# A change to a kernel

A Trainium2 kernel in raw Bass. Each change is traced through the code before it is run; then its result is given, and at the end why.

## The inputs

From the reference program:

~~~python
kernel_name = 'mk_prb_d1_jaxref_r4_513f70'
~~~

The reference program's inputs, by name, type and shape:

~~~text
L0_attn_x: float32 [1, 2048, 512]
L0_attn_slope_rate: float32 [16, 1, 1]
L0_attn_W_qkvu: float32 [2048, 512]
L0_attn_W_out: float32 [512, 512]
L0_ffn_w_router: float32 [512]
L0_ffn_wq: float32 [512, 2048]
L0_ffn_bq: float32 [2048]
L0_ffn_wk: float32 [512, 1024]
L0_ffn_bk: float32 [1024]
L0_ffn_wv: float32 [512, 1024]
L0_ffn_bv: float32 [1024]
L0_ffn_wo: float32 [2048, 512]
L0_ffn_w_gate: float32 [512, 2048]
L0_ffn_w_up: float32 [512, 2048]
L0_ffn_w_down: float32 [2048, 512]
L0_ffn_ln1_w: float32 [512]
L0_ffn_ln2_w: float32 [512]
~~~

## The kernel

This version passes the check below. Parts that the changes do not touch are left out, as marked.

~~~python
import math
import concourse.bass as bass
from concourse import mybir
from contextlib import ExitStack
P = 128
N_TOK, DM = 2048, 512
NH, DH = 16, 32
NK = DM // P
GROUP = 256
G = N_TOK // GROUP
CH = GROUP // P
N_TILES = N_TOK // P
SEL = N_TOK // 8
NS = SEL // P
FH, FKV, FD = 16, 8, 128
NPROJ = 8
PER_SLOT = NPROJ // CH
XT_AHEAD = 4
NX, NXN, NXR, NUO = 4, 4, 3, 3
KB = 1024
def build(nc, x, xT, WT, WoT, s_hid, s_head, w_router, wq, bq, wk, bk, wv, bv, wo, w_gate, w_up,
          w_down, ln1, ln2, rope, scores, ln_all, xn_all, uo_all, out):
    f32, f32r, bf16, i32 = mybir.dt.float32, mybir.dt.float32r, mybir.dt.bfloat16, mybir.dt.int32
    ALU, ACT = mybir.AluOpType, mybir.ActivationFunctionType
    V, S, T, Q = nc.vector, nc.scalar, nc.tensor, nc.gpsimd
    x_t = x.rearrange("(n p) d -> n p d", p=P)
    xT_t = xT.rearrange("(n p) d -> n p d", p=P)
    xn_t = xn_all.rearrange("(n p) d -> n p d", p=P)
    out_t = out.rearrange("(n p) d -> n p d", p=P)
# ... lines 30 to 33 left out
    with ctx:
        start_of_sbuf, end_of_sbuf = nc.sbuf_base + 31 & ~31, nc.sbuf_usable_end
        def at(name, kb, shape, dt=f32):
            offset = start_of_sbuf + int(kb * KB)
            size = math.prod(shape[1:]) * (2 if dt == bf16 else 4)
            assert offset + size <= end_of_sbuf, name
            return nc.alloc_sbuf_tensor_at(name, shape, dt, offset=offset)
        W_SPLIT = {q: tuple(at(f"W{q}{part}", 16 * n + 8 * i, [P, NK, DM], f32r) for i, part in enumerate("hl"))
# ... lines 42 to 46 left out
        KR = at("KR", 64, [P, FKV, SEL])
        x1, delta = (at(n, kb, [P, NS, DM]) for n, kb in (("x1", 64), ("delta", 68)))
        KT, QT, VT, UT = ([at(f"{n}{p}", 80 + 16 * p + 4 * i, [P, CH, DM] if n == "VT" else [P, NK, GROUP]) for p in range(2)]
# ... lines 50 to 53 left out
        QR = [at(f"QR{i}", kb, [P, 4, SEL]) for i, kb in enumerate((112, 158, 96, 104))]
        MTh, MTl = ([at(f"MT{i}{part}", kb, [P, 4, SEL], f32r) for i, kb in enumerate(homes)]
                    for part, homes in (("h", (112, 158, 96, 104)), ("l", (116, 162, 100, 108))))
        VA = [at(f"VA{i}", kb, [P, NS, DM]) for i, kb in enumerate((92, 120))]
        X = [at(f"X{i}", kb, [P, DM]) for i, kb in enumerate((120, 122, 124, 112))]
        XN = [at(f"XN{i}", kb, [P, DM]) for i, kb in enumerate((126, 128, 130, 212))]
        s_bc = at("s_bc", 120, [P, N_TOK])
        one_hot = at("one_hot", 120, [P, N_TILES, SEL], bf16)
        ties = at("ties", 128, [P, N_TOK], bf16)
        XA = at("XA", 132, [P, 2, NK, P])
        MR = at("MR", 154, [P, 2, 2 * P])
        hs = at("hs", 132, [P, NS, DM])
        marks = [at(f"marks{i}", 136 + 4 * i, [P, N_TOK], bf16) for i in range(2)]
        lag, ahead = (at(n, kb, [P, P]) for n, kb in (("lag", 136), ("ahead", 136.5)))
        score_rows = at("score_rows", 136, [N_TILES, P])
        dump = at("dump", 140, [P, DM])
        xsn = at("xsn", 136, [P, NS, DM])
        tab = at("tab", 140, [P, NS * 2 * FD])
        XR = [at(f"XR{i}", kb, [P, DM]) for i, kb in enumerate((140, 142, 190))]
        HTh, HTl = (at(n, kb, [P, NK, SEL], f32r) for n, kb in (("HTh", 144), ("HTl", 148)))
        CS = at("CS", 152, [P, 2, SEL])
        raw_out = at("raw_out", 144, [P, NK, DM])
        uoh, uol = ([at(f"{n}{i}", kb, [P, NK, P], f32r) for i, kb in enumerate(homes)]
                    for n, homes in (("uoh", (154, 132, 186)), ("uol", (156, 134, 188))))
        DEC, A = (at(n, kb, [P, NH, P]) for n, kb in (("DEC", 158), ("A", 166)))
        QD, KD = at("QD", 174, [P, NK, P]), at("KD", 176, [P, DM])
        qdec, sq = (at(n, kb, [P, NK, P]) for n, kb in (("qdec", 178), ("sq", 180)))
        state, state_dec = (at(n, kb, [P, NK, DH]) for n, kb in (("state", 184), ("state_dec", 186)))
        kdec = at("kdec", 182, [P, DM])
        uo = at("uo", 190, [P, 2, NK, P])
        park_l, park_h = (at(n, kb, [P, 2, NK, P], f32r) for n, kb in (("park_l", 190), ("park_h", 116)))
        sq_sum = at("sq_sum", 194.5, [P, P])
        SM, PR, PN = (at(n, kb, [P, 2, 3 * P]) for n, kb in (("SM", 166), ("PR", 169), ("PN", 172)))
        PT = at("PT", 175, [P, 2, 3 * P])
# ... lines 88 to 104 left out
        def col(n):
            taken[0] += n
            assert taken[0] <= 340
            return small[:, taken[0] - n:taken[0]]
        def cols2(n):
            return col(2 * n).rearrange("p (a b) -> p a b", a=2)
        mv, var_eps, gain, shift, ms_all, r_all = col(2 * N_TILES), *(col(N_TILES) for _ in range(5))
# ... lines 112 to 116 left out
        score_all, n_ge, n_gt, n_eq, rank, chosen, place, before = (col(N_TILES) for _ in range(8))
# ... lines 118 to 120 left out
        def wide(w):
            return lambda i: w.rearrange("(k p) n -> p k n", p=P)[:, :, i * DM:(i + 1) * DM]
        def tall(w):
            return lambda i: w.rearrange("(h p) n -> p h n", p=P)[:, 4 * i:4 * i + 4, :]
        source = {"K": wide(wk), "V": wide(wv), "Q": wide(wq), "O": tall(wo), "G": wide(w_gate), "U": wide(w_up),
                  "D": tall(w_down)}
        order = ["K0", "V0", "Q0", "V1", "Q1", "K1", "Q2", "O0", "Q3", "O1", "O2", "O3",
                 "G0", "U0", "G1", "U1", "D0", "G2", "U2", "D1", "G3", "U3", "D2", "D3"]
        block_of = {k: n for n, k in enumerate(order)}
        def halves(b):
            return whi[b % 3], wlo[b % 3]
        units = [("K0", 0), ("V0", 0), ("K0", 1), ("V0", 1), ("Q0", 0), ("V1", 0), ("Q0", 1), ("V1", 1)]
        units += [(k, p) for k in ("Q1", "K1", "Q2", "Q3") for p in range(2)]
        in_chunks = 8
        unit_of_step = {1: 8, 2: 9, 3: 10, 4: 11, 5: 12, 6: 13, 8: 14, 9: 15}
        PT_AT, PV_AT, WO_AT = 2, 3, 4
        STEPS = FH + WO_AT
        late_outs, last_outs = (10, 11, 12), (13, 14, 15)
        out_steps = [0, 2, 4, 5, 7, 10, 11, 12, 13, 14]
        out_at = {h: n for n, h in enumerate(out_steps)}
        bank_jobs = [("unit", u) for u in range(in_chunks)]
        for h in range(STEPS):
            bank_jobs += [("unit", unit_of_step[h])] if h in unit_of_step else []
            bank_jobs += [("out", out_at[h])] if h in out_at else []
        bank_jobs += [("out", N) for N in late_outs]
        def job_bank(kind, n):
            if kind == "out" and n in last_outs:
                return (B[4], B[5], B[0])[n - last_outs[0]]
            return B[2 + bank_jobs.index((kind, n)) % 2]
        def unit_needed(h):
            kv = h // (FH // FKV)
            return max(units.index((f"Q{h // 4}", h % 4 // 2)), units.index((f"K{kv // 4}", kv % 4 // 2))) + 1
        def unit_dst(u):
            k, p = units[u]
            i = int(k[1])
            if k[0] == "V":
                return VA[i][:, p, :]
            return QR[i][:, 2 * p:2 * p + 2, :] if k[0] == "Q" else KR[:, 4 * i + 2 * p:4 * i + 2 * p + 2, :]
        def value_bias(h):
            return bqkv[:, FKV + FH + h // (FH // FKV):FKV + FH + h // (FH // FKV) + 1]
        def kq_count(u):
            return sum(units[n][0][0] != "V" for n in range(u + 1))
        def value_count(u):
            return u + 1 - kq_count(u)
        hi_after = {2: "O0", 4: "Q3", 6: "O1", 8: "O2", 9: "O3", 12: "G0"}
        load_at = {0: "Q3", 1: "O1", 3: "O2", 5: "O3", 7: "G0", 9: "U0", 10: "G1", 13: "U1", 19: "D0"}
        def ln_tiles(N):
            return [M for M in (2 * N + 7, 2 * N + 8) if NXN <= M < N_TILES]
        RANK, CHOOSE, INDEX, HIDDEN = 6, 10, 11, 12
        def ranked(N, position):
            return 4 * (N - RANK) + position if RANK <= N < RANK + N_TILES // 4 else None
        psum = ctx.enter_context(nc.psum_tensor("banks", [P, 8, 512], f32))
        B = [psum[:, n, :] for n in (0, 7, 1, 2, 4, 3, 6, 5)]
# ... lines 174 to 176 left out
        def rms_bank(N):
            return pick_bank if N in (N_TILES - 3, N_TILES - 2) else out_bank
        def sum_of(j):
            return sums[:, j, :]
        def column_of(h):
            return (h % 4 + h // 4) % 4
        def by_row(h):
            return NK * (h % 4) + h // 4
        def xt_bank(M):
            return B[6] if M == 1 else turn_bank
        def proj_bank(tile):
            return B[{2: 0, 3: 1, 4: 4, 5: 7}.get(tile, 2 + tile % 2)]
        def tiles4(ap):
            return ap.rearrange("p (k m) -> p k m", k=4)
        def chunk(tiles, N):
            return tiles[N // CH % 2][:, :, N % CH * P:(N % CH + 1) * P]
        def sems(names):
            return [ctx.enter_context(nc.semaphore(n)) for n in names.split()]
        class Chain:
            def __init__(self, eng, done):
                self.eng, self.done, self.n = eng, done, 0
            def link(self, ins):
                self.n += 1
                ins.then_inc(self.done, 1)
                self.eng.wait_ge(self.done, self.n)
        x_in, xn_out = sems("x_in_0 x_in_1 x_in_2 x_in_3"), sems("xn_out_0 xn_out_1 xn_out_2 xn_out_3")
        ln_out, xt_sub, xt_ok = sems("ln_out_0 ln_out_1 ln_out_2 ln_out_3"), *sems("xt_sub xt_ok")
        xa_in, uo_out = (sems(f"{n}_even {n}_odd") for n in ("xa_in", "uo_out"))
        xr_in, stored, raw_in, ur_in = (sems(f"{n}_0 {n}_1 {n}_2") for n in ("xr_in", "stored", "raw_in", "ur_in"))
        shead_in, shid_in, wr_in, sbc_in, score_out = sems("shead_in shid_in wr_in sbc_in score_out")
        part_in, out_w_in = sems("part_in out_w_in")
        w_raw_k, w_raw_q = sems("w_k_0 w_k_1 w_k_2 w_k_3"), sems("w_q_0 w_q_1 w_q_2 w_q_3")
        w_raw = dict(zip("VU", sems("w_raw_v w_raw_u")))
        picked, scattered, base_out, sums_in = sems("picked scattered base_out sums_in")
        consts, iota_ok, masks_ok, tok_ok, lag_ok = sems("consts iota_ok masks_ok tok_ok lag_ok")
        decays_ok, dec_ok, causal_ok = sems("decays_ok dec_ok causal_ok")
        k_w_hi, k_w_lo, q_w_hi, q_w_lo, v_w_hi, v_w_lo = sems("k_w_hi k_w_lo q_w_hi q_w_lo v_w_hi v_w_lo")
        u_w_hi, u_w_lo, o_w_hi, o_w_lo = sems("u_w_hi u_w_lo o_w_hi o_w_lo")
        var_ok, rstd_ok, xn_ok, score_ok, gains_ok = sems("var_ok rstd_ok xn_ok score_ok gains_ok")
        xt_ps, xt_hi, xt_lo, proj_ps, proj_sb = sems("xt_ps xt_hi xt_lo proj_ps proj_sb")
        q_dec, kt_ps, k_dec = sems("q_dec kt_ps k_dec")
        s_ps, masked, inter_ps, kv_ps, pv_ps = sems("s_ps masked inter_ps kv_ps pv_ps")
        state_dk, state_ok, uo_ok, sq_ok, sum_sq, rms_ps, ms_ok, r_ok = sems(
            "state_dk state_ok uo_ok sq_ok sum_sq rms_ps ms_ok r_ok")
        uo_hi, uo_lo, out_ps, base_ok, final_ok = sems("uo_hi uo_lo out_ps base_ok final_ok")
        turned_ps, turned_ok, compared, tied, counted = sems("turned_ps turned_ok compared tied counted")
        rank_ok, cnt_ps, oh_ok, idx_ps, idx_ok, pick_read = sems("rank_ok cnt_ps oh_ok idx_ps idx_ok pick_read")
        dve_chain, pool_chain, state_zero = sems("dve_chain pool_chain state_zero")
        fw_hi, fw_lo = sems("fw_hi fw_lo")
        var_s_ok, r_s_ok, hs_ok, ht_ps, tab_ps = sems("var_s_ok r_s_ok hs_ok ht_ps tab_ps")
        cs_ok, ht_hi, ht_lo, sel_ok = sems("cs_ok ht_hi ht_lo sel_ok")
        unit_ps, unit_b, rope_ok, value_ok = sems("unit_ps unit_b rope_ok value_ok")
        sc_ps, sm_ok, exp_ok, pn_ok, pt_ps, pt_ok = sems("sc_ps sm_ok exp_ok pn_ok pt_ps pt_ok")
        sum_ok, ot_ps, ot_hi, ot_lo, wo_ps = sems("sum_ok ot_ps ot_hi ot_lo wo_ps")
        gate_exp, gate_ok = sems("gate_exp gate_ok")
        ao_ok, g_ps, u_ps, sg_ok, mt_ok, mt_hi, mt_lo = sems("ao_ok g_ps u_ps sg_ok mt_ok mt_hi mt_lo")
        down_ps, delta_ok = sems("down_ps delta_ok")
        def last_use(b):
            if b < 3:
                return proj_ps, NPROJ * (G - 1) + 2 * (b + 2)
            k, i = order[b - 3][0], int(order[b - 3][1])
            if k in "KVQ":
                return unit_ps, units.index((f"{k}{i}", 1)) + 1
            return {"O": (wo_ps, 4 * i + 4), "G": (g_ps, 2 * i + 2), "U": (u_ps, 2 * i + 2),
                    "D": (down_ps, i + 1)}[k]
        def proj_tiles(N):
            group = N // CH + 1
            return [NPROJ * group + PER_SLOT * (N % CH) + i for i in range(PER_SLOT)] if group < G else []
        def unit_at(N, position):
            return 4 * (N - (N_TILES - CH)) + position if N >= N_TILES - CH else None
# ... lines 247 to 249 left out
        def _(sp):
            def load_x(M):
                if M >= NX:
                    sp.wait_ge(xn_ok, M - NX + 1)
                sp.dma_start(X[M % NX][:], x_t[M]).then_inc(x_in[M % NX], 16)
            def store_xn(M):
                sp.wait_ge(xn_ok, M + 1)
                sp.dma_start(xn_t[M], XN[M % NXN][:]).then_inc(xn_out[M % NXN], 16)
            def store_ln(M):
                sp.wait_ge(rstd_ok, M + 1)
                sp.dma_start(ln_all[M].rearrange("(p t) -> p t", t=2), mv[:, M, :]).then_inc(ln_out[M % NXN], 16)
            def load_turned(M):
                if M >= NXN + 2:
                    sp.wait_ge(xt_lo, M - 1)
                sp.dma_start(XA[:, M % 2].rearrange("p k t -> p (k t)"), xT_t[M]).then_inc(xa_in[M % 2], 16)
                sp.wait_ge(ln_out[M % NXN], 16 * (M // NXN))
                sp.dma_start(MR[:, M % 2, :], ln_all[M].partition_broadcast(P)).then_inc(xa_in[M % 2], 16)
            def store_uo(N):
                sp.wait_ge(uo_lo, N + 1)
                for part, src in enumerate((park_h, park_l)):
                    sp.dma_start(uo_all[N, part], src[:, N % 2].bitcast(f32).rearrange("p k m -> p (k m)"))\
                        .then_inc(uo_out[N % 2], 16)
            def load_uo(N):
                if N == 0:
                    sp.wait_ge(xt_lo, N_TILES)
                elif N == 1:
                    sp.wait_ge(ht_ps, 2), sp.wait_ge(sel_ok, NS)
                elif N == 2:
                    sp.wait_ge(state_ok, N_TILES - 1)
                else:
                    sp.wait_ge(out_ps, N - NUO + 1)
                sp.wait_ge(uo_out[N % 2], 32 * (N // 2 + 1))
                for part, dst in enumerate((uoh, uol)):
                    sp.dma_start(dst[N % NUO][:].bitcast(f32).rearrange("p k m -> p (k m)"), uo_all[N, part])\
                        .then_inc(ur_in[N % NUO], 16)
            def load_x_again(N):
                if N < 2:
                    sp.wait_ge(tab_ps, 1)
                elif N < NXR:
                    for c in range(2):
                        sp.wait_ge(uo_out[c], 32 * N_TILES // 2)
                else:
                    sp.wait_ge(stored[N % NXR], 16 * (N // NXR))
                sp.dma_start(XR[N % NXR][:], x_t[N]).then_inc(xr_in[N % NXR], 16)
            def store(N):
                sp.wait_ge(final_ok, N + 1)
                sp.dma_start(out_t[N], XR[N % NXR][:]).then_inc(stored[N % NXR], 16)
            def store_base(N):
                sp.wait_ge(base_ok, N + 1)
                sp.dma_start(out_t[N], XR[N % NXR][:]).then_inc(base_out, 16)
            def load_sums(N):
                sp.wait_ge(scattered, 16 * NS), sp.wait_ge(base_out, 16 * len(last_outs))
                sp.dma_start(XR[N % NXR][:], out_t[N]).then_inc(sums_in, 16)
            def load_block(b):
                k = order[b]
                if b == 0:
                    sp.wait_ge(idx_ps, 1)
                elif b < 3:
                    sp.wait_ge(proj_ps, NPROJ * (G - 1) + 2)
                else:
                    sp.wait_ge(fw_lo, b - 2)
                sp.dma_start(raw[b % 3][:], source[k[0]](int(k[1]))).then_inc(raw_in[b % 3], 16)
            load_x(0)
            sp.dma_start(shead, s_head.partition_broadcast(P)).then_inc(shead_in, 16)
            load_x(1)
# ... lines 315 to 372 left out
            for h in range(STEPS):
                if h in out_at:
                    n = out_at[h]
                    load_uo(n + NUO)
                    store(n)
                    load_x_again(n + 2)
                    if h == out_steps[-1]:
                        load_x_again(n + 3)
                if h in load_at:
                    load_block(block_of[load_at[h]])
            for b in range(block_of["D0"] + 1, len(order)):
                load_block(b)
                if b == block_of["D0"] + 1:
                    for N in late_outs:
                        store(N)
                    for N in last_outs:
                        load_uo(N)
                        load_x_again(N)
                if b == block_of["D0"] + 3:
                    for N in last_outs:
                        store_base(N)
            for N in last_outs:
                load_sums(N)
            for N in last_outs:
                store(N)
            for c in range(NXR):
                sp.wait_ge(stored[c], 16 * len(range(c, N_TILES, NXR)))
        @block.scalar
        def _(act):
            def first_weights_hi(q, loaded, done, quarters):
                for k in quarters:
                    act.wait_ge(loaded[k], 16)
                    S.activation(W_SPLIT[q][0][:, k, :], raw_w[q][:, k, :], ACT.Copy).then_inc(done, 1)
            def weights_hi(q, high):
                act.wait_ge(w_raw[q], 16)
                for k in range(NK):
                    S.activation(W_SPLIT[q][0][:, k, :], raw_w[q][:, k, :], ACT.Copy).then_inc(high, 1)
            def out_weights_hi():
                act.wait_ge(out_w_in, 16)
                S.activation(Woh[:], raw_out[:], ACT.Copy).then_inc(o_w_hi, 1)
            def xt_high(M):
                if M < NXN:
                    act.wait_ge(xt_ps, M + 1)
                    src = tiles4(xt_bank(M)[:])
                else:
                    act.wait_ge(xt_ok, M - NXN + 1)
                    src = XA[:, M % 2]
                act.wait_ge(proj_ps, NPROJ * max(M // CH - 1, 0))
                S.activation(xTh[:, M // CH % 2, :, M % CH * P:(M % CH + 1) * P], src, ACT.Copy).then_inc(xt_hi, 1)
# ... lines 422 to 440 left out
            def count_marks(n):
                if n is not None:
                    act.wait_ge(compared, n + 1)
                    S.activation(marks[n % 2][:], marks[n % 2][:], ACT.Copy, accum_out=n_ge[:, n:n + 1])\
                        .then_inc(counted, 1)
            def mean_square(N):
                act.wait_ge(rms_ps, N + 1)
                S.activation(ms_all[:, N:N + 1], rms_bank(N)[:, 0:1], ACT.Identity, bias=eps_rms).then_inc(ms_ok, 1)
            def decay_tables(part):
                act.wait_ge(iota_ok, 3), act.wait_ge(lag_ok, 1), act.wait_ge(shead_in, 16)
                if part == 1:
                    act.wait_ge(shid_in, 16)
                    for k in range(NK):
                        S.activation(QD[:, k, :], ahead[:], ACT.Exp, scale=shid[:, k:k + 1])
                    S.activation(bdec, shid, ACT.Exp, scale=-float(P))
                    S.activation(KD[:].rearrange("p (h d) -> p h d", h=NH), shead.unsqueeze(2).to_broadcast([P, NH, DH]),
                                 ACT.Exp, scale=age).then_inc(decays_ok, 1)
                for h in (range(0, 4), range(4, 8), range(8, NH))[part]:
                    ins = S.activation(DEC[:, by_row(h), :], lag[:], ACT.Exp, scale=shead[:, h:h + 1])
                ins.then_inc(decays_ok, 1)
            def block_hi(b):
                act.wait_ge(raw_in[b % 3], 16 * (b // 3 + 1))
                act.wait_ge(*last_use(b))
                S.activation(halves(b)[0][:], raw[b % 3][:], ACT.Copy).then_inc(fw_hi, 1)
            def hidden_high(n):
                act.wait_ge(part_in, 16 * 5)
                for k in range(NK):
                    act.wait_ge(ht_ps, NK // 2 * n + k // 2 + 1)
                    if n and k == 0:
                        act.wait_ge(unit_ps, len(units))
                    ins = S.activation(HTh[:, k, :], B[k // 2][:, (k % 2) * SEL:(k % 2 + 1) * SEL], ACT.Copy,
                                       scale=ln12[:, n, k:k + 1])
                    if k % 2:
                        ins.then_inc(ht_hi, 1)
            def unit_values(u):
                act.wait_ge(unit_ps, u + 1)
                S.activation(unit_dst(u), job_bank("unit", u)[:], ACT.Copy).then_inc(value_ok, 1)
            def uo_high(N):
                act.wait_ge(uo_ok, N + 1)
                if N >= 2:
                    act.wait_ge(uo_out[N % 2], 32 * (N // 2))
                S.activation(park_h[:, N % 2], uo[:, N % 2], ACT.Copy).then_inc(uo_hi, 1)
            def base(N):
                act.wait_ge(xr_in[N % NXR], 16 * (N // NXR + 1)), act.wait_ge(gains_ok, 1)
                S.activation(XR[N % NXR][:], XR[N % NXR][:], ACT.Identity, scale=gain[:, N:N + 1],
                             bias=shift[:, N:N + 1]).then_inc(base_ok, 1)
            def in_position(N, position, tiles):
                u = unit_at(N, position)
                if tiles:
                    evacuate(tiles[position])
                elif u is not None and units[u][0][0] == "V":
                    unit_values(u)
            act.wait_ge(consts, 1)
            S.activation(table_dump[:, 0:1], eps_rms, ACT.Exp)
            decay_tables(0)
            first_weights_hi("K", w_raw_k, k_w_hi, (0, 1))
            xt_high(0)
# ... lines 498 to 504 left out
            for N in slots_of_chunks:
# ... lines 506 to 537 left out
                if N == N_TILES - 1:
                    act.wait_ge(sel_ok, NS)
                    S.activation(gate, sel_score, ACT.Exp, scale=-1.0).then_inc(gate_exp, 1)
                    mean_square(N - 1)
                    block_hi(5)
# ... lines 543 to 549 left out
            def normalised(h):
                act.wait_ge(sum_ok, h + 1)
                if h >= 2:
                    act.wait_ge(pt_ps, h - 1)
                for t, cols in ((0, slice(0, P)), (1, slice(P, 3 * P))):
                    ins = S.activation(PN[:, h % 2, cols], PR[:, h % 2, cols], ACT.Copy, scale=pinv[:, h % 2, t:t + 1])
                ins.then_inc(pn_ok, 1)
            for h in range(STEPS):
# ... lines 558 to 581 left out
                if 0 <= g < FH:
                    act.wait_ge(ot_ps, g + 1)
                    if g >= 2:
                        act.wait_ge(wo_ps, g - 1)
                    S.activation(OTh[:, g % 2, :], B[5][:, 0:SEL], ACT.Identity, bias=value_bias(g)).then_inc(ot_hi, 1)
                if h == FH + 1:
                    block_hi(block_of["U0"])
# ... lines 589 to 618 left out
        def _(dve):
# ... lines 620 to 623 left out
            def ln_stats(M):
                s = M % NX
                dve.wait_ge(x_in[s], 16 * (M // NX + 1))
                ch.link(V.bn_stats(stats[:, s, :], X[s][:]))
                ch.link(V.bn_aggr(mv[:, M, :], stats[:, s, :]))
                V.tensor_scalar(var_eps[:, M:M + 1], mv[:, M, 1:2], 1e-5, None, ALU.add).then_inc(var_ok, 1)
            def ln_norm(M):
                s = M % NX
                dve.wait_ge(rstd_ok, M + 1)
                if M >= NXN:
                    dve.wait_ge(xn_out[M % NXN], 16 * (M // NXN)), dve.wait_ge(score_ok, M - NXN + 1)
                    dve.wait_ge(xt_ps, min(M - NXN + 1, NXN))
                V.tensor_scalar(XN[M % NXN][:], X[s][:], mv[:, M, 0:1], rstd[:, M:M + 1], ALU.subtract,
                                ALU.mult).then_inc(xn_ok, 1)
            def router(M):
                dve.wait_ge(wr_in, 16), dve.wait_ge(xn_ok, M + 1)
                if M:
                    dve.wait_ge(score_ok, M)
                V.tensor_tensor_reduce(out=dump[:], in0=XN[M % NXN][:], in1=wr_b[:], scale=1.0, scalar=0.0, op0=ALU.mult,
                                       op1=ALU.add, accum_out=score_all[:, M:M + 1]).then_inc(score_ok, 1)
            def gains():
                ch.link(V.tensor_tensor(shift, mv[:, :, 0], rstd, ALU.mult))
                V.tensor_scalar(gain, rstd, 1.0, None, ALU.add)
                V.tensor_scalar(shift, shift, -1.0, None, ALU.mult).then_inc(gains_ok, 1)
            def xt_low(M):
                at = slice(M % CH * P, (M % CH + 1) * P)
                dve.wait_ge(xt_hi, M + 1)
                src = tiles4(xt_bank(M)[:]) if M < NXN else XA[:, M % 2]
                V.tensor_tensor(xTl[:, M // CH % 2, :, at], src, xTh[:, M // CH % 2, :, at].bitcast(f32),
                                ALU.subtract).then_inc(xt_lo, 1)
            def turned_norm(M):
                dve.wait_ge(xa_in[M % 2], 32 * ((M - NXN) // 2 + 1))
                both = MR[:, M % 2, :].rearrange("p (m t) -> p m t", t=2)
                V.tensor_tensor(XA[:, M % 2], XA[:, M % 2], both[:, :, 0].unsqueeze(1).to_broadcast([P, NK, P]),
                                ALU.subtract).then_inc(xt_sub, 1)
                dve.wait_ge(xt_sub, M - NXN + 1)
                V.tensor_tensor(XA[:, M % 2], XA[:, M % 2], both[:, :, 1].unsqueeze(1).to_broadcast([P, NK, P]),
                                ALU.mult).then_inc(xt_ok, 1)
            def scores_turned():
                dve.wait_ge(turned_ps, 1)
                V.tensor_copy(score_rows[:], pick_bank[0:N_TILES, 0:P]).then_inc(turned_ok, 1)
            def first_weights_lo(q, high, done, quarters=range(NK)):
                for k in quarters:
                    dve.wait_ge(high, k + 1)
                    V.tensor_tensor(W_SPLIT[q][1][:, k, :], raw_w[q][:, k, :], W_SPLIT[q][0][:, k, :].bitcast(f32),
                                    ALU.subtract).then_inc(done, 1)
# ... lines 670 to 683 left out
            def choose_tokens():
                dve.wait_ge(counted, N_TILES), dve.wait_ge(tied, N_TILES)
                ch.link(V.tensor_tensor(rank, n_ge, n_eq, ALU.add))
                V.tensor_scalar(chosen, rank, float(SEL), None, ALU.is_lt)
                V.tensor_scalar(chosen_b[:], rank, float(SEL), None, ALU.is_lt).then_inc(rank_ok, 1)
            def place_tokens():
                dve.wait_ge(cnt_ps, 1), dve.wait_ge(rank_ok, 1)
                ch.link(V.tensor_copy(n_gt, pick_bank[:, N_TILES:2 * N_TILES]))
                ch.link(V.tensor_tensor_scan(before, n_gt, n_ge, 0.0, ALU.add, ALU.bypass))
                ch.link(V.tensor_tensor(before, before, n_gt, ALU.subtract))
                V.tensor_tensor(place, pick_bank[:, 0:N_TILES], before, ALU.add).then_inc(pick_read, 1)
                ch.link(V.tensor_scalar(n_eq, chosen, -float(N_TOK), float(N_TOK), ALU.mult, ALU.add))
                dve.wait_ge(pick_read, 1)
                ch.link(V.tensor_tensor(place, place, n_eq, ALU.add))
                for n in range(N_TILES):
                    ins = V.tensor_scalar(one_hot[:, n, :], slots[:], place[:, n:n + 1], None, ALU.is_equal)
                ins.then_inc(oh_ok, 1)
            def token_indices():
                dve.wait_ge(idx_ps, 1)
                V.tensor_copy(idx_f, pick_bank[:, 0:2 * NS]).then_inc(pick_read, 1)
                dve.wait_ge(pick_read, 2)
                for t in range(NS):
                    ins = V.scalar_tensor_tensor(out=idx[:, t:t + 1], in0=idx_f[:, 2 * t + 1:2 * t + 2],
                                                 scalar=float(P), in1=idx_f[:, 2 * t:2 * t + 1], op0=ALU.mult,
                                                 op1=ALU.add)
                ins.then_inc(idx_ok, 1)
            def mask(N):
                dve.wait_ge(s_ps, N + 1), dve.wait_ge(pv_ps, N), dve.wait_ge(dec_ok, 1)
                for r in range(4):
                    heads = slice(NK * r, NK * r + NK)
                    V.tensor_tensor(A[:, heads, :], tiles4(score_banks[r][:]), DEC[:, heads, :], ALU.mult)\
                        .then_inc(masked, 1)
            def key_decayed(N):
                dve.wait_ge(kt_ps, N + 1), dve.wait_ge(kv_ps, N)
                V.tensor_tensor(kdec[:], turn_bank[:], KD[:], ALU.mult).then_inc(k_dec, 1)
            def new_state(N):
                dve.wait_ge(kv_ps, N + 1), dve.wait_ge(state_dk, N + 1)
                V.tensor_tensor(state[:], turn_bank[:, 0:P].rearrange("p (k e) -> p k e", k=NK), state_dec[:], ALU.add)\
                    .then_inc(state_ok, 1)
            def gated(N):
                dve.wait_ge(pv_ps, N + 1)
                if N >= 2:
                    dve.wait_ge(uo_out[N % 2], 32 * (N // 2))
                V.tensor_tensor(uo[:, N % 2], sums, chunk(UT, N), ALU.mult).then_inc(uo_ok, 1)
            def squares_summed(N):
                dve.wait_ge(sq_ok, N + 1), dve.wait_ge(rms_ps, N)
                V.tensor_reduce(out=sq_sum[:], in_=sq[:].rearrange("p k m -> p m k"), axis=mybir.AxisListType.X,
                                op=ALU.add).then_inc(sum_sq, 1)
            def normed(n, src):
                for t in range(NS):
                    ins = V.tensor_tensor_reduce(out=hs_of[n][:, t, :], in0=src[:, t, :], in1=src[:, t, :], scale=1.0,
                                                 scalar=0.0, op0=ALU.mult, op1=ALU.add, accum_out=sumsq[:, t:t + 1])
                ch.link(ins)
                V.tensor_scalar(ms_s, sumsq, 1.0 / DM, 1e-6, ALU.mult, ALU.add).then_inc(var_s_ok, 1)
                dve.wait_ge(r_s_ok, n + 1)
                for t in range(NS):
                    ins = V.tensor_scalar(hs_of[n][:, t, :], src[:, t, :], r_s[:, t:t + 1], None, ALU.mult)
                ins.then_inc(hs_ok, 1)
            def hidden_low(n):
                for k in range(NK):
                    dve.wait_ge(ht_hi, NK // 2 * n + k // 2 + 1)
                    V.scalar_tensor_tensor(out=HTl[:, k, :], in0=B[k // 2][:, (k % 2) * SEL:(k % 2 + 1) * SEL],
                                           scalar=ln12[:, n, k:k + 1], in1=HTh[:, k, :].bitcast(f32), op0=ALU.mult,
                                           op1=ALU.subtract).then_inc(ht_lo, 1)
            def rotations():
                dve.wait_ge(tab_ps, 1)
                V.tensor_copy(CS[:].rearrange("p a m -> p (a m)"), tab_bank[:]).then_inc(cs_ok, 1)
            def selected_scores():
                dve.wait_ge(ht_ps, 2)
                for t in range(NS):
                    ins = V.tensor_tensor_reduce(out=hs[:, t, :], in0=xsn[:, t, :], in1=wr_b[:], scale=1.0, scalar=0.0,
                                                 op0=ALU.mult, op1=ALU.add, accum_out=sel_score[:, t:t + 1])
                    ins.then_inc(sel_ok, 1)
                    dve.wait_ge(sel_ok, t + 1)
            def low_of(dst, src, high, done):
                V.tensor_tensor(dst, src, high.bitcast(f32), ALU.subtract).then_inc(done, 1)
            def stage(u):
# ... lines 761 to 765 left out
                if n:
                    dve.wait_ge(rope_ok, n)
                half = P // 2
                for i in range(2):
# ... lines 770 to 778 left out
                if u >= in_chunks:
                    dve.wait_ge(unit_b, n + 1)
                    V.tensor_tensor(unit_dst(u), rope1[:], rope2[:], ALU.add).then_inc(rope_ok, 1)
            def in_position(N, position):
                compare(ranked(N, position))
                u = unit_at(N, position)
                if u is not None:
                    stage(u)
            def uo_low(N):
                dve.wait_ge(uo_hi, N + 1)
                low_of(park_l[:, N % 2], uo[:, N % 2], park_h[:, N % 2], uo_lo)
            def final(N):
                dve.wait_ge(out_ps, N + 1), dve.wait_ge(base_ok, N + 1)
                if N in last_outs:
                    dve.wait_ge(sums_in, 16 * len(last_outs))
                dve.wait_ge(r_ok, 1 + N // (N_TILES // 2))
                V.scalar_tensor_tensor(out=XR[N % NXR][:], in0=job_bank("out", N)[:], scalar=r_all[:, N:N + 1],
                                       in1=XR[N % NXR][:], op0=ALU.mult, op1=ALU.add).then_inc(final_ok, 1)
            hs_of = (hs, delta)
            dve.wait_ge(iota_ok, 1)
            V.tensor_scalar(lag[:], lag[:], 0.0, None, ALU.min).then_inc(lag_ok, 1)
            for M in range(CH):
                ln_stats(M)
            for M in range(CH):
                ln_norm(M)
            first_weights_lo("K", k_w_hi, k_w_lo, (0,))
            for M in range(CH):
                xt_low(M)
            first_weights_lo("K", k_w_hi, k_w_lo, (1, 2, 3))
            first_weights_lo("Q", q_w_hi, q_w_lo)
# ... lines 809 to 939 left out
            for t in range(NS):
                dve.wait_ge(down_ps, 4 + t)
                V.scalar_tensor_tensor(out=delta[:, t, :], in0=B[6 + t][:], scalar=gate[:, t:t + 1], in1=ao[:, t, :],
                                       op0=ALU.mult, op1=ALU.add).then_inc(delta_ok, 1)
            for N in last_outs:
                final(N)
        @block.gpsimd
        def _(pool):
# ... lines 948 to 969 left out
            def ln_rstd(tiles):
                pool.wait_ge(var_ok, tiles[-1] + 1), pool.wait_ge(consts, 1)
                s = slice(tiles[0], tiles[-1] + 1)
                Q.tensor_tensor(rstd[:, s], var_eps[:, s], minus_half[:, s], ALU.pow).then_inc(rstd_ok, len(tiles))
            def out_rms(part):
                pool.wait_ge(ms_ok, (part + 1) * N_TILES // 2)
                some = slice(part * N_TILES // 2, (part + 1) * N_TILES // 2)
                Q.tensor_tensor(r_all[:, some], ms_all[:, some], minus_half[:, some], ALU.pow).then_inc(r_ok, 1)
            def rows_rms(n):
                pool.wait_ge(var_s_ok, n + 1), pool.wait_ge(hs_ok, n)
                Q.tensor_tensor(r_s, ms_s, minus_half[:, 0:NS], ALU.pow).then_inc(r_s_ok, 1)
            def out_weights_lo():
                pool.wait_ge(o_w_hi, 1)
                for k in range(NK):
                    ins = Q.tensor_tensor(Wol[:, k, :], raw_out[:, k, :], Woh[:, k, :].bitcast(f32), ALU.subtract)
                ins.then_inc(o_w_lo, 1)
            def q_decayed(N):
                pool.wait_ge(inter_ps, N), pool.wait_ge(decays_ok, 3), pool.wait_ge(proj_sb, NPROJ * (N // CH) + 4)
                Q.tensor_tensor(qdec[:], chunk(QT, N), QD[:], ALU.mult).then_inc(q_dec, 1)
            def state_decayed(N):
                pool.wait_ge(state_ok, N), pool.wait_ge(state_zero, 1), pool.wait_ge(decays_ok, 3)
                Q.tensor_tensor(state_dec[:], state[:], bdec.unsqueeze(2).to_broadcast([P, NK, DH]), ALU.mult)\
                    .then_inc(state_dk, 1)
            def gather():
                pool.wait_ge(idx_ok, 1)
                for t in range(NS):
                    for dst, src in ((xsn[:, t, :], xn_all), (tab[:, t * 2 * FD:(t + 1) * 2 * FD], rope)):
                        Q.indirect_dma_start(out=dst, out_offset=None, in_=src,
                                             in_offset=bass.IndirectOffsetOnAxis(ap=idx[:, t:t + 1], axis=0))\
                            .then_inc(picked, 16)
            def rotated(u):
                pool.wait_ge(unit_b, kq_count(u))
                Q.tensor_tensor(unit_dst(u), rope1[:], rope2[:], ALU.add).then_inc(rope_ok, 1)
            def block_lo(b):
                pool.wait_ge(fw_hi, b + 1)
                high, low = halves(b)
                for k in range(4):
                    ins = Q.tensor_tensor(low[:, k, :], raw[b % 3][:, k, :], high[:, k, :].bitcast(f32), ALU.subtract)
                ins.then_inc(fw_lo, 1)
# ... lines 1009 to 1064 left out
            for t in range(NS):
                pool.wait_ge(delta_ok, t + 1)
                if t == 0:
                    for c in range(NXR):
                        pool.wait_ge(stored[c], 16 * len(range(c, last_outs[0], NXR)))
                    pool.wait_ge(base_out, 16 * len(last_outs))
                Q.indirect_dma_start(out=out, out_offset=bass.IndirectOffsetOnAxis(ap=idx[:, t:t + 1], axis=0),
                                     in_=delta[:, t, :], in_offset=None, compute_op=ALU.add).then_inc(scattered, 16)
            pool.wait_ge(scattered, 16 * NS)
        @block.tensor
        def _(pe):
            def split_matmuls(dst, lhs, rhs, first, last):
                (lh, ll), (rh, rl) = lhs, rhs
                T.matmul(dst, lh, rh, start=first, stop=False)
                T.matmul(dst, lh, rl, start=False, stop=False)
                return T.matmul(dst, ll, rh, start=False, stop=last)
            def transposed(M):
                pe.wait_ge(masks_ok, 1), pe.wait_ge(xn_ok, M + 1)
                if M >= 2:
                    pe.wait_ge(xt_lo, M)
                for k in range(NK):
                    ins = T.transpose(xt_bank(M)[:, k * P:(k + 1) * P], XN[M][:, k * P:(k + 1) * P], ident[:])
                ins.then_inc(xt_ps, 1)
# ... lines 1088 to 1146 left out
            def rms(N):
                pe.wait_ge(sum_sq, N + 1), pe.wait_ge(consts, 1)
                if N in (N_TILES - 3, N_TILES - 2):
                    pe.wait_ge(masked, 4 * N + 8)
                T.matmul(rms_bank(N)[:, 0:1], sq_sum[:], mean1, start=True, stop=True).then_inc(rms_ps, 1)
            def project_out(N):
                pe.wait_ge(o_w_hi, 1), pe.wait_ge(o_w_lo, 1), pe.wait_ge(ur_in[N % NUO], 32 * (N // NUO + 1))
                if N not in last_outs:
                    bank_free(("out", N))
                for k in range(NK):
                    ins = split_matmuls(job_bank("out", N)[:], (uoh[N % NUO][:, k, :], uol[N % NUO][:, k, :]), (Woh[:, k, :], Wol[:, k, :]),
                                        k == 0, k == NK - 1)
                ins.then_inc(out_ps, 1)
            def keys_turned(N):
                pe.wait_ge(xt_lo, NXN), pe.wait_ge(state_ok, N)
                for k in range(NK):
                    ins = T.transpose(turn_bank[:, k * P:(k + 1) * P], chunk(KT, N)[:, k, :], ident[:])
                ins.then_inc(kt_ps, 1)
# ... lines 1165 to 1180 left out
            def new_keys_values(N):
                pe.wait_ge(k_dec, N + 1)
                for h in range(NH):
                    j, r = h // 4, h % 4
                    cols = slice(DH * h, DH * h + DH)
                    ins = T.matmul(turn_bank[DH * r:DH * r + DH, j * DH:(j + 1) * DH], kdec[:, cols],
                                   VT[N // CH % 2][:, N % CH, cols], start=True, stop=True)
                ins.then_inc(kv_ps, 1)
            def scores_turned():
                pe.wait_ge(score_ok, N_TILES), pe.wait_ge(masked, 4 * RANK)
                T.transpose(pick_bank[0:N_TILES, 0:P], score_all, ident[:]).then_inc(turned_ps, 1)
            def count_chosen():
                pe.wait_ge(rank_ok, 1), pe.wait_ge(tok_ok, 1), pe.wait_ge(masked, 4 * CHOOSE + 4)
                T.matmul(pick_bank[:, 0:N_TILES], above[:], chosen_b[:], start=True, stop=True)
                T.matmul(pick_bank[:, N_TILES:2 * N_TILES], ones_sq[:], chosen_b[:], start=True, stop=True)\
                    .then_inc(cnt_ps, 1)
            def index_chosen():
                pe.wait_ge(oh_ok, 1), pe.wait_ge(masked, 4 * INDEX + 4)
                for t in range(NS):
                    for n in range(N_TILES):
                        ins = T.matmul(pick_bank[:, 2 * t:2 * t + 2], one_hot[:, n, t * P:(t + 1) * P], tok2[:, n, :],
                                       start=n == 0, stop=n == N_TILES - 1)
                ins.then_inc(idx_ps, 1)
            def rotations_turned():
                pe.wait_ge(picked, 16 * 2 * NS), pe.wait_ge(masked, 4 * HIDDEN + 8)
                for half in range(2):
                    for t in range(NS):
                        at = half * SEL + t * P
                        ins = T.transpose(tab_bank[:, at:at + P],
                                          tab[:, t * 2 * FD + half * P:t * 2 * FD + (half + 1) * P], ident[:])
                ins.then_inc(tab_ps, 1)
            def hidden_transposed(n):
                pe.wait_ge(hs_ok, n + 1)
                for k in range(NK):
                    for t in range(NS):
                        at = (k % 2) * SEL + t * P
                        ins = T.transpose(B[k // 2][:, at:at + P], (hs, delta)[n][:, t, k * P:(k + 1) * P], ident[:])
                    if k % 2:
                        ins.then_inc(ht_ps, 1)
            def block_ready(b):
                pe.wait_ge(fw_hi, b + 1), pe.wait_ge(fw_lo, b + 1)
            def bank_free(job):
                n = bank_jobs.index(job) - 2
                if n < 0:
                    pe.wait_ge(proj_sb, NPROJ * G + n + 1)
                elif bank_jobs[n][0] == "out":
                    pe.wait_ge(final_ok, bank_jobs[n][1] + 1)
                else:
                    u = bank_jobs[n][1]
                    if units[u][0][0] == "V":
                        pe.wait_ge(value_ok, value_count(u))
                    else:
                        pe.wait_ge(unit_b, kq_count(u))
            def pair(bank, b, p):
                high, low = halves(b)
                for i in range(2):
                    cols = slice((2 * p + i) * P, (2 * p + i + 1) * P)
                    for k in range(NK):
                        ins = split_matmuls(bank[:, i * SEL:(i + 1) * SEL], (high[:, k, cols], low[:, k, cols]),
                                            (HTh[:, k, :], HTl[:, k, :]), k == 0, k == NK - 1)
                return ins
# ... lines 1242 to 1256 left out
            def in_position(N, position):
                tiles, u = proj_tiles(N), unit_at(N, position)
                if tiles:
                    project(tiles[position])
                elif u is not None:
                    if u == 0:
                        pe.wait_ge(ht_hi, NK // 2), pe.wait_ge(ht_lo, NK)
                    unit(u)
            def awake(times):
                pe.wait_ge(masks_ok, 1)
                for n in range(times):
                    T.matmul(B[0][:, 0:P], ident[:], ident[:], start=True, stop=True)
# ... lines 1269 to 1308 left out
            for h in range(STEPS):
                if h == 0:
                    pe.wait_ge(ms_ok, N_TILES - 1)
                if h < FH:
                    kv = h // (FH // FKV)
                    pe.wait_ge(rope_ok, kq_count(unit_needed(h) - 1)), pe.wait_ge(masked, 4 * N_TILES)
                    if h == 1:
                        pe.wait_ge(uo_ok, N_TILES), pe.wait_ge(sq_ok, N_TILES)
# ... lines 1317 to 1335 left out
                if 0 <= g < FH:
                    kv = g // (FH // FKV)
                    cols = slice(kv % 4 * FD, (kv % 4 + 1) * FD)
                    pe.wait_ge(value_ok, value_count(units.index((f"V{kv // 4}", 1))))
                    pe.wait_ge(pt_ok, g + 1), pe.wait_ge(ot_lo, g)
                    T.matmul(B[5][:, 0:SEL], VA[kv // 4][:, 0, cols], PT[:, g % 2, 0:SEL], start=True, stop=False)
# ... lines 1342 to 1360 left out
            def gate_up(j):
                for k, done, first in (("G", g_ps, 0), ("U", u_ps, 2)):
                    b = block_of[f"{k}{j}"]
                    block_ready(b)
                    for p in range(2):
                        m = 2 * j + p
                        if m >= 2:
                            pe.wait_ge(sg_ok if k == "G" else mt_ok, m - 1)
                        elif k == "U":
                            pe.wait_ge(final_ok, last_outs[0])
                        ins = pair(B[first + m % 2], b, p)
                        ins.then_inc(done, 1)
# ... lines 1373 to 1394 left out
_NAMES = ("w_router", "wq", "bq", "wk", "bk", "wv", "bv", "wo", "w_gate", "w_up", "w_down")
def kernel(**inputs):
# ... lines 1397 to 1399 left out
    W = {k: np.asarray(v) for k, v in inputs.items()}
# ... lines 1401 to 1421 left out
    args = {n[3:]: nc.dram_tensor(n, a.shape, mybir.dt.from_np(a.dtype), kind="ExternalInput").ap()
            for n, a in data.items()}
    scores = nc.dram_tensor("scores", [N_TOK], mybir.dt.float32).ap()
    ln_all = nc.dram_tensor("ln_all", [N_TILES, 2 * P], mybir.dt.float32).ap()
    xn_all = nc.dram_tensor("xn_all", [N_TOK, DM], mybir.dt.float32).ap()
    uo_all = nc.dram_tensor("uo_all", [N_TILES, 2, P, DM], mybir.dt.float32).ap()
    out = nc.dram_tensor("out", [N_TOK, DM], mybir.dt.float32, kind="ExternalOutput").ap()
# ... lines 1429 to 1432 left out
~~~

## The check

Each version is built for the chip and then run in the instruction-level simulator with its race detector on. The run must end, and the outputs must be finite and agree with the reference within bounds. A version can fail by a data race, a semaphore race, a deadlock, NaN or inf, wrong values, a read of memory that it has not written, or a refusal by the build. The simulator fills memory that was never written with NaN and refuses most reads of bytes that still belong to an earlier tile.

## Change 1, to the kernel above

~~~diff
--- before.py
+++ after.py
@@ -69,7 +69,7 @@
         dump = at("dump", 140, [P, DM])
         xsn = at("xsn", 136, [P, NS, DM])
         tab = at("tab", 140, [P, NS * 2 * FD])
-        XR = [at(f"XR{i}", kb, [P, DM]) for i, kb in enumerate((140, 142, 190))]
+        XR = [at(f"XR{i}", kb, [P, DM]) for i, kb in enumerate((140, 142, 190, 152))]
         HTh, HTl = (at(n, kb, [P, NK, SEL], f32r) for n, kb in (("HTh", 144), ("HTl", 148)))
         CS = at("CS", 152, [P, 2, SEL])
         raw_out = at("raw_out", 144, [P, NK, DM])
@@ -135,8 +135,8 @@
         unit_of_step = {1: 8, 2: 9, 3: 10, 4: 11, 5: 12, 6: 13, 8: 14, 9: 15}
         PT_AT, PV_AT, WO_AT = 2, 3, 4
         STEPS = FH + WO_AT
-        late_outs, last_outs = (10, 11, 12), (13, 14, 15)
-        out_steps = [0, 2, 4, 5, 7, 10, 11, 12, 13, 14]
+        late_outs, last_outs = (9, 10, 11), (12, 13, 14, 15)
+        out_steps = [0, 2, 4, 7, 10, 11, 12, 13, 14]
         out_at = {h: n for n, h in enumerate(out_steps)}
         bank_jobs = [("unit", u) for u in range(in_chunks)]
         for h in range(STEPS):
@@ -145,7 +145,7 @@
         bank_jobs += [("out", N) for N in late_outs]
         def job_bank(kind, n):
             if kind == "out" and n in last_outs:
-                return (B[4], B[5], B[0])[n - last_outs[0]]
+                return (B[4], B[5], B[0], B[1])[n - last_outs[0]]
             return B[2 + bank_jobs.index((kind, n)) % 2]
         def unit_needed(h):
             kv = h // (FH // FKV)
@@ -202,7 +202,8 @@
         x_in, xn_out = sems("x_in_0 x_in_1 x_in_2 x_in_3"), sems("xn_out_0 xn_out_1 xn_out_2 xn_out_3")
         ln_out, xt_sub, xt_ok = sems("ln_out_0 ln_out_1 ln_out_2 ln_out_3"), *sems("xt_sub xt_ok")
         xa_in, uo_out = (sems(f"{n}_even {n}_odd") for n in ("xa_in", "uo_out"))
-        xr_in, stored, raw_in, ur_in = (sems(f"{n}_0 {n}_1 {n}_2") for n in ("xr_in", "stored", "raw_in", "ur_in"))
+        stored, raw_in, ur_in = (sems(f"{n}_0 {n}_1 {n}_2") for n in ("stored", "raw_in", "ur_in"))
+        xr_in = sems("xr_in_0 xr_in_1 xr_in_2 xr_in_last")
         shead_in, shid_in, wr_in, sbc_in, score_out = sems("shead_in shid_in wr_in sbc_in score_out")
         part_in, out_w_in = sems("part_in out_w_in")
         w_raw_k, w_raw_q = sems("w_k_0 w_k_1 w_k_2 w_k_3"), sems("w_q_0 w_q_1 w_q_2 w_q_3")
@@ -231,6 +232,10 @@
         gate_exp, gate_ok = sems("gate_exp gate_ok")
         ao_ok, g_ps, u_ps, sg_ok, mt_ok, mt_hi, mt_lo = sems("ao_ok g_ps u_ps sg_ok mt_ok mt_hi mt_lo")
         down_ps, delta_ok = sems("down_ps delta_ok")
+        def rows_of(N):
+            return XR[N % NXR] if N < N_TILES - 1 else XR[NXR]
+        def rows_in(N):
+            return (xr_in[N % NXR], 16 * (N // NXR + 1)) if N < N_TILES - 1 else (xr_in[NXR], 16)
         def last_use(b):
             if b < 3:
                 return proj_ps, NPROJ * (G - 1) + 2 * (b + 2)
@@ -288,18 +293,20 @@
                 elif N < NXR:
                     for c in range(2):
                         sp.wait_ge(uo_out[c], 32 * N_TILES // 2)
+                elif N == N_TILES - 1:
+                    sp.wait_ge(rope_ok, kq_count(len(units) - 1))
                 else:
                     sp.wait_ge(stored[N % NXR], 16 * (N // NXR))
-                sp.dma_start(XR[N % NXR][:], x_t[N]).then_inc(xr_in[N % NXR], 16)
+                sp.dma_start(rows_of(N)[:], x_t[N]).then_inc(rows_in(N)[0], 16)
             def store(N):
                 sp.wait_ge(final_ok, N + 1)
-                sp.dma_start(out_t[N], XR[N % NXR][:]).then_inc(stored[N % NXR], 16)
+                sp.dma_start(out_t[N], rows_of(N)[:]).then_inc(stored[N % NXR], 16)
             def store_base(N):
                 sp.wait_ge(base_ok, N + 1)
-                sp.dma_start(out_t[N], XR[N % NXR][:]).then_inc(base_out, 16)
+                sp.dma_start(out_t[N], rows_of(N)[:]).then_inc(base_out, 16)
             def load_sums(N):
                 sp.wait_ge(scattered, 16 * NS), sp.wait_ge(base_out, 16 * len(last_outs))
-                sp.dma_start(XR[N % NXR][:], out_t[N]).then_inc(sums_in, 16)
+                sp.dma_start(rows_of(N)[:], out_t[N]).then_inc(sums_in, 16)
             def load_block(b):
                 k = order[b]
                 if b == 0:
@@ -386,11 +393,13 @@
                     for N in late_outs:
                         store(N)
                     for N in last_outs:
-                        load_uo(N)
+                        if N < N_TILES - 1:
+                            load_uo(N)
                         load_x_again(N)
                 if b == block_of["D0"] + 3:
                     for N in last_outs:
                         store_base(N)
+            load_uo(N_TILES - 1)
             for N in last_outs:
                 load_sums(N)
             for N in last_outs:
@@ -481,8 +490,8 @@
                     act.wait_ge(uo_out[N % 2], 32 * (N // 2))
                 S.activation(park_h[:, N % 2], uo[:, N % 2], ACT.Copy).then_inc(uo_hi, 1)
             def base(N):
-                act.wait_ge(xr_in[N % NXR], 16 * (N // NXR + 1)), act.wait_ge(gains_ok, 1)
-                S.activation(XR[N % NXR][:], XR[N % NXR][:], ACT.Identity, scale=gain[:, N:N + 1],
+                act.wait_ge(*rows_in(N)), act.wait_ge(gains_ok, 1)
+                S.activation(rows_of(N)[:], rows_of(N)[:], ACT.Identity, scale=gain[:, N:N + 1],
                              bias=shift[:, N:N + 1]).then_inc(base_ok, 1)
             def in_position(N, position, tiles):
                 u = unit_at(N, position)
@@ -792,8 +801,8 @@
                 if N in last_outs:
                     dve.wait_ge(sums_in, 16 * len(last_outs))
                 dve.wait_ge(r_ok, 1 + N // (N_TILES // 2))
-                V.scalar_tensor_tensor(out=XR[N % NXR][:], in0=job_bank("out", N)[:], scalar=r_all[:, N:N + 1],
-                                       in1=XR[N % NXR][:], op0=ALU.mult, op1=ALU.add).then_inc(final_ok, 1)
+                V.scalar_tensor_tensor(out=rows_of(N)[:], in0=job_bank("out", N)[:], scalar=r_all[:, N:N + 1],
+                                       in1=rows_of(N)[:], op0=ALU.mult, op1=ALU.add).then_inc(final_ok, 1)
             hs_of = (hs, delta)
             dve.wait_ge(iota_ok, 1)
             V.tensor_scalar(lag[:], lag[:], 0.0, None, ALU.min).then_inc(lag_ok, 1)
~~~

### Trace

1. The hunks in order.
- `XR` gains `XR[3]` at 152, 2 KiB per partition.
- `late_outs` becomes (9, 10, 11), `last_outs` (12, 13, 14, 15), and step 5 leaves `out_steps`; this shifts `out_at`, `bank_jobs` and banks `B[2]`/`B[3]`.
- `job_bank` gives the last outs `B[4]`, `B[5]`, `B[0]`, `B[1]`.
- `xr_in` is split off with a fourth semaphore.
- `rows_of` and `rows_in` are new.
- `load_x_again`, `store`, `store_base`, `load_sums`, `base` and `final` go through them; tile 15 waits on `rope_ok` instead of `stored`.
- `load_uo(15)` moves to after the block loop.

2. Space of `XR[3]`. `DM` = 512 fp32 is 2048 bytes, so it covers 152 to 154. `CS`, `[P, 2, SEL]`, is 2*256*4 = 2048 bytes on exactly that range. Below it, `HTl` (148, 4*256*4 = 4096 bytes) and `raw_out` (144, 8 KiB) both end at 152. Above it, `MR` and `uoh0` start at 154. Among the printed buffers only `CS` overlaps. Some allocations (lines 42 to 46, 50 to 53, 88 to 104) are left out.

3. Is `CS` dead when x tile 15 lands? `rotations` writes it and raises `cs_ok`; the rope stage (partly left out) consumes the rotation table. The new wait is `sp.wait_ge(rope_ok, kq_count(len(units) - 1))`. There are 16 units, four of them V (V0 and V1, p = 0 and 1), so `kq_count(15)` = 12. Each K or Q unit raises `rope_ok` once, in `rotated` or in `stage`, so 12 is the total. The last adds are behind `dve.wait_ge(unit_b, n + 1)`, after the rope products that they read. So 12 means every product has been formed. It closes at that wait.

4. Loads of x under the new numbers. In the steps `load_x_again(n + 2)` gives N = 2..10, and the last step (h = 14, n = 8) adds 11. `last_outs` adds 12 to 15. Tiles 0 and 1 need their own calls in left-out lines, which the change does not alter. Tile 11 waits `stored[2]` >= 48, from stores 2, 5, 8; `store(8)` is called just before. Tile 12 waits `stored[0]` >= 64, from 0, 3, 6, 9; 13 needs 1, 4, 7, 10; 14 needs 2, 5, 8, 11. Stores 9, 10, 11 are issued by `for N in late_outs: store(N)` just before. All are reached.

5. Semaphore of tile 15. `rows_in(15)` is (`xr_in[3]`, 16), raised by one DMA only. For 12, `xr_in[0]` must reach 16*5 = 80, from loads 0, 3, 6, 9, 12; load 15 no longer adds to it. Load 12 is gated by store 9, which follows the earlier consumers. The Trainium skill's DMA page warns that two DMAs in flight on one semaphore can fill each other's count. `store(12)` and `store(15)` do share `stored[0]` in flight, but after them only the final wait 16*6 = 96 remains, the full total. The pool's `range(c, 12, 3)` asks for 64 on each `stored`, met by stores 0 to 11 before any store of 12 or later can be issued. No early pass is possible.

6. The out slots. `load_uo(n + NUO)` for n = 0..8 loads 3..11; 12, 13, 14 follow in `last_outs`, waiting `out_ps` >= 10, 11, 12, all met by the late projections 9, 10, 11. `load_uo(15)` waits `out_ps` >= 13, which is the projection of 12, now a last out. Left where it was, that wait could have held back the later weight blocks. Now all `load_block` and `store_base` calls come first. Slot 0 is overwritten only after projection 12 has read it, and `ur_in[0]` then goes from 160 to 192, as `project_out(15)` asks. Could it cross with `load_sums`? `load_uo(15)` precedes the wait on `scattered`, so projection 15 does not need the scatter.

7. Bank jobs. The new indices are: units 0 to 7; out0 8; u8 9; u9 10; out1 11; u10 12; u11 13; out2 14; u12 15; u13 16; out3 17; u14 18; u15 19; out4 20; out5 to out8 21 to 24; late 25 to 27. `job_bank` alternates `B[2]` and `B[3]`, and `bank_free` waits for the job two earlier. u13 (h = 6) now waits for final 2, projected at h = 4; before, out3 waited for that final at h = 5, so it is needed later, not sooner. u15 (h = 9) waits for final 3, projected at h = 7, the same spacing as its former wait on out4. out4 waits for u14's `unit_b`. Both sides compute the bank from the same function. `gate_up` on U waits `final_ok` >= `last_outs[0]` = 12, so late outs 9 to 11 have left `B[2]` and `B[3]`. The list closes.

8. The last banks. `project_out` skips `bank_free` for `last_outs`, so order must come from the PE program, whose calls are left out (1373 to 1394). `B[0]` and `B[1]` hold G for even and odd m; m = 6 and m = 7 are the last. The old program put tile 15 in `B[0]`, so it had to follow the reader of m = 6. The new tile 15 in `B[1]` needs `sg_ok` >= 8. Does a printed wait give that? Not directly. A projection behind the last down product would be covered, because that product needs all eight `mt` parts, and each needs its gate. Moving `load_uo(15)` behind every block is consistent with such a late place. Tile 12 in `B[4]` and 13 in `B[5]` use the former two banks, 14 the former `B[0]`. `down` writes `B[6 + t]`, disjoint from these. The order for `B[1]` stays unproved, as does whether the left-out callers loop over `last_outs` or name its elements.

9. Base, scatter and final. `store_base` raises `base_out` to 64, the value that `load_sums` and the pool use through `len(last_outs)`. The scatter waits for all stores below 12 and for base_out, so base rows reach DRAM before the accumulate; the sums are read back after `scattered`. `load_sums(15)` writes `XR[3]` after `store_base(15)` read it. `final` waits `sums_in` >= 64 from four loads, the full count, and `out_ps` >= 16. `base_ok` reaches 16 if ACT's left-out calls follow the tuples. `scalar_tensor_tensor` takes one PSUM tensor and one SBUF tensor, and the Trainium skill's PSUM page limits VectorE to one PSUM tensor input, so it is legal.

10. Weighing. The riskiest new access is projection 15 into `B[1]`, which rests on left-out ordering; next is `XR[3]` over `CS`, closed by the `rope_ok` wait of 12. The cycle risk at `load_uo(15)` is met by its move behind the blocks. No printed line yields a fault; the forecast is that it passes, with a bank race or hang in the hidden PE lines as the residual.

Verdict before the run: it passes the check (chance of passing: 74 in 100).

### Result

The version passed the check.

## Why change 1 passed

A near version failed with a semaphore race:

~~~text
SemaphoreRace: Activation (I-1415) waits for semaphore $118 xr_in_0 >= 80, which can be met by SP (I-521) (incremented it to 80) and also by SP (I-535) (incremented it to 96): on hardware the wait may pass after either.
~~~

From that version to this one:

~~~diff
--- before.py
+++ after.py
@@ -203,5 +203,6 @@
         ln_out, xt_sub, xt_ok = sems("ln_out_0 ln_out_1 ln_out_2 ln_out_3"), *sems("xt_sub xt_ok")
         xa_in, uo_out = (sems(f"{n}_even {n}_odd") for n in ("xa_in", "uo_out"))
-        xr_in, stored, raw_in, ur_in = (sems(f"{n}_0 {n}_1 {n}_2") for n in ("xr_in", "stored", "raw_in", "ur_in"))
+        stored, raw_in, ur_in = (sems(f"{n}_0 {n}_1 {n}_2") for n in ("stored", "raw_in", "ur_in"))
+        xr_in = sems("xr_in_0 xr_in_1 xr_in_2 xr_in_last")
         shead_in, shid_in, wr_in, sbc_in, score_out = sems("shead_in shid_in wr_in sbc_in score_out")
         part_in, out_w_in = sems("part_in out_w_in")
@@ -234,4 +235,6 @@
         def rows_of(N):
             return XR[N % NXR] if N < N_TILES - 1 else XR[NXR]
+        def rows_in(N):
+            return (xr_in[N % NXR], 16 * (N // NXR + 1)) if N < N_TILES - 1 else (xr_in[NXR], 16)
         def last_use(b):
             if b < 3:
@@ -295,5 +298,5 @@
                 else:
                     sp.wait_ge(stored[N % NXR], 16 * (N // NXR))
-                sp.dma_start(rows_of(N)[:], x_t[N]).then_inc(xr_in[N % NXR], 16)
+                sp.dma_start(rows_of(N)[:], x_t[N]).then_inc(rows_in(N)[0], 16)
             def store(N):
                 sp.wait_ge(final_ok, N + 1)
@@ -488,5 +491,5 @@
                 S.activation(park_h[:, N % 2], uo[:, N % 2], ACT.Copy).then_inc(uo_hi, 1)
             def base(N):
-                act.wait_ge(xr_in[N % NXR], 16 * (N // NXR + 1)), act.wait_ge(gains_ok, 1)
+                act.wait_ge(*rows_in(N)), act.wait_ge(gains_ok, 1)
                 S.activation(rows_of(N)[:], rows_of(N)[:], ACT.Identity, scale=gain[:, N:N + 1],
                              bias=shift[:, N:N + 1]).then_inc(base_ok, 1)
~~~

The tightest place is the load count on `xr_in`. Tile 15 now has its own rows, `XR[3]`, so its load no longer waits `stored[0]` >= 80, that is, for the store of tile 12. It waits only for `rope_ok` >= 12. Loads 12 and 15 can then be in flight together, and 15 % 3 = 0 = 12 % 3.

In the near version both raised `xr_in_0`: load 12 brings it to 80 and load 15 to 96, while `base(12)` waits for 80. That is the message's pair: the Activation wait "xr_in_0 >= 80", met by SP I-521 (80) and also by SP I-535 (96). That the two are loads 12 and 15 follows from 16*5 and 16*6.

The line that prevents it is `return (xr_in[N % NXR], 16 * (N // NXR + 1)) if N < N_TILES - 1 else (xr_in[NXR], 16)`, used by both the load and `base`. `xr_in_0` now ends at 80 and `xr_in_last` has one increment. In the kernel before the change, the `stored` wait ordered load 15 after store 12, hence after `base(12)` and `final(12)`.

The rule is the message's; the DMA page gives the chip's ground, that two DMAs in flight on one semaphore can fill each other's count.

The trace in hindsight. Step 5 decided it: one DMA raises `xr_in[3]`, and "load 15 no longer adds to it". Step 4 holds as well: "Tile 12 waits `stored[0]` >= 64, from 0, 3, 6, 9; 13 needs 1, 4, 7, 10" is what `load_x_again` gives, and step 5 uses that gate of load 12. The counts recompute: `kq_count(15)` = 12, `stored[0]` ends at 96, `ur_in[0]` at 192. The pass settles for the checker the doubts resting on left-out lines: step 8's order of tile 15 in `B[1]`, step 3's last readers of `CS`, and step 9's ACT calls. Step 6's remark that the old place of `load_uo(15)` might hold back weights is not run.

To carry over. When one tile of a rotating load gets its own buffer and drops the wait that spaced the loads, check whether it still raises the semaphore of a load that may be in flight; if so, a wait for the earlier count can be met by either.
